# A change to a kernel

A Trainium2 kernel in Tile for eight cores. Each change is traced through the code before it is run; then its result is given, and at the end why.

## The inputs

From the reference program:

~~~python
kernel_name = 'mk_seq_postln_d2_jaxref_r8_f10104'
~~~

The reference program's inputs, by name, type and shape, before any split over the cores:

~~~text
L0_attn_hidden_states: bfloat16 [2, 1024, 256]
L0_attn_Wqkv_w: bfloat16 [4096, 256]
L0_attn_Wqkv_b: bfloat16 [4096]
L0_attn_lambda_q1: bfloat16 [128]
L0_attn_lambda_k1: bfloat16 [128]
L0_attn_lambda_q2: bfloat16 [128]
L0_attn_lambda_k2: bfloat16 [128]
L0_attn_subln_w: bfloat16 [256]
L0_attn_out_w: bfloat16 [256, 2048]
L0_attn_out_b: bfloat16 [256]
L0_ffn_W1: bfloat16 [1024, 256]
L0_ffn_W2: bfloat16 [256, 1024]
L0_ffn_W3: bfloat16 [1024, 256]
L1_attn_Wq: bfloat16 [256, 256]
L1_attn_bq: bfloat16 [256]
L1_attn_Wk: bfloat16 [256, 256]
L1_attn_bk: bfloat16 [256]
L1_attn_Wv: bfloat16 [256, 256]
L1_attn_bv: bfloat16 [256]
L1_attn_Wo: bfloat16 [256, 256]
L1_attn_bo: bfloat16 [256]
L1_ffn_w12: bfloat16 [8, 256, 256]
L1_ffn_w3: bfloat16 [8, 256, 128]
L1_ffn_router_w: bfloat16 [8, 256]
L1_ffn_expert_bias: bfloat16 [8]
L1_ffn_sw1: bfloat16 [1024, 256]
L1_ffn_sw2: bfloat16 [1024, 256]
L1_ffn_sw3: bfloat16 [256, 1024]
~~~

## The kernel

This version passes the check below. Parts that the changes do not touch are left out, as marked.

~~~python
import math
import numpy as np
import concourse.bass as bass
from concourse import mybir
from concourse.libnrt import (
    PhysicalAddress,
    get_dma_mask_from_physical,
    logical_to_physical_core_id,
)
BF = mybir.dt.bfloat16
HF = mybir.dt.float16
F32 = mybir.dt.float32
AF = mybir.ActivationFunctionType
ALU = mybir.AluOpType
AX = mybir.AxisListType
POOL = mybir.EngineType.Pool
LAMBDA_INIT = 0.8 - 0.6 * math.exp(-0.3)
EPS = 1e-5
SHIFT = 24.0
STEEP = 3
GROUPS = [list(range(8))]
def input_shard_spec():
    return {
        "L0_attn_hidden_states": ("core_a", None, None),
        "L0_attn_out_w": (None, ("core_b", "hbm")),
    }
def _slopes():
    start = 2 ** (-(2 ** (-(math.log2(16) - 3))))
    return np.array([start * start**i for i in range(16)], dtype=np.float32)
def _bf16(a):
    u = np.asarray(a, np.float32).view(np.uint32).astype(np.uint64)
    u = (u + 0x7FFF + ((u >> 16) & 1)) & 0xFFFF0000
    return u.astype(np.uint32).view(np.float32)
def _rank_targets(arm, ranks, per):
    lg0 = arm.logical - arm.logical % 8
# ... lines 36 to 40 left out
        free = get_dma_mask_from_physical(me, pd) & ~taken
# ... lines 42 to 47 left out
    return out
def _transfer(pa, mask, sem, src, dst):
    return bass.RemoteDMATransfer(
        dma_engine_mask=mask,
        srcs=[src],
        dsts=[bass.Dst(dst, rid=pa.rid, pnc=pa.pnc, write_sem=sem)],
        alu_op=bass.HOSTGEN_ALU_COPY,
    )
def _tables(nc):
    sl = _slopes()
    s_hi = sl.astype(np.float16).astype(np.float32)
    s_lo = sl - s_hi
    p = np.arange(128)
    tok = 4 * (p % 32) + p // 32
    eye = np.eye(128, dtype=np.float32)
    mask0 = (p[:, None] <= tok[None, :]).astype(np.float32)
    pc = np.array([[bin(a & b).count("1") & 1 for b in range(128)] for a in range(128)])
    had = (1.0 - 2.0 * pc).astype(np.float32)
    spread = np.zeros((2, 128, 128), np.float32)
    for par in range(2):
        for hr in range(4):
            for d in range(16):
                spread[par, 16 * (4 * par + hr) + d, 32 * hr + d] = 1.0
    kconst = np.zeros((128, 8, 128), np.float32)
    for hr in range(4):
        kconst[32 * hr + 16] = 1.0
        kconst[32 * hr + 17] = kconst[32 * hr + 18] = 128 * np.arange(8)[:, None] + tok[None, :]
    hmask = np.zeros((128, 4), np.float32)
    for hr in range(4):
        hmask[32 * hr : 32 * hr + 32, hr] = 1.0
    iota8 = np.tile(np.arange(8, dtype=np.float32), (128, 1))
    c_main = np.concatenate([eye, mask0, had], axis=1).astype(np.float16)
    c_late = np.concatenate([spread[0], spread[1], kconst.reshape(128, 1024), hmask, iota8], axis=1).astype(np.float16)
    c_safe = np.zeros((4, 128, 640), np.float32)
    c_dyn = np.zeros((4, 128, 1024 + 384 + 64), np.float32)
    for c in range(4):
        qc = np.zeros((128, 4, 256), np.float32)
        for ht in range(4):
            for hr in range(4):
                h = 4 * ht + hr
                qc[32 * hr + 16, ht] = -sl[h] * (4 * np.arange(256) + c) - SHIFT
                qc[32 * hr + 17, ht] = s_hi[h]
                qc[32 * hr + 18, ht] = s_lo[h]
        keys = (128 * np.arange(4)[:, None] + tok[None, :]).reshape(512)
        c_safe[c, :, 0:512] = keys[None, :] <= 4 * p[:, None] + c
        c_safe[c, :, 512:] = mask0.T
        m1 = np.ones((128, 384), np.float32)
        dm = (tok[:, None] <= 4 * np.arange(32)[None, :] + c).astype(np.float32)
        for c0 in (0, 160, 256, 352):
            m1[:, c0 : c0 + 32] = dm
        m1[:, 128:160] = m1[:, 320:352] = 0.0
        c_dyn[c, :, 0:1024] = qc.reshape(128, 1024)
        c_dyn[c, :, 1024:1408] = m1
        c_dyn[c, :, 1408:1440] = -30000.0
        c_dyn[c, :, 1440:] = 30000.0 * (dm - 1.0)
    d_main = nc.inline_tensor(c_main, name="c_main")
    d_late = nc.inline_tensor(c_late, name="c_late")
    d_dyn = nc.inline_tensor(np.concatenate(list(c_dyn), axis=0).astype(np.float16), name="c_dyn")
    d_safe = nc.inline_tensor(np.concatenate(list(c_safe), axis=0).astype(np.float16), name="c_safe")
    return d_main, d_late, d_dyn, d_safe
def _run(tc, ins, out, tables, good, safe):
    from contextlib import ExitStack
    nc = tc.nc
    x = ins["L0_attn_hidden_states"]
    d_main, d_late, d_dyn, d_safe = tables
    with ExitStack() as es:
        wp = es.enter_context(tc.sbuf_pool(name="wp", bufs=1))
        sm = es.enter_context(tc.sbuf_pool(name="sm", bufs=3))
        wk = es.enter_context(tc.sbuf_pool(name="wk", bufs=2))
        l0_stack = ExitStack()
        l0 = l0_stack.enter_context(tc.sbuf_pool(name="l0", bufs=1))
        l0_psum = ExitStack()
        pS = es.enter_context(tc.psum_pool(name="pS", bufs=2))
        pO = l0_psum.enter_context(tc.psum_pool(name="pO", bufs=4))
        def S_tile():
            return pS.tile([128, 2, 512], F32, name="ps_s", tag="s")
        pool = {}
        def O_tile():
            return pool["o"].tile([128, 512], F32, name="ps_o", tag="o")
        def R_tile():
            return pool["r"].tile([128, 512], F32, name="ps_o", tag=pool["t"])
        pool["o"], pool["x"], pool["r"], pool["t"] = pO, pO, pO, "o"
        T = nc.sync.dma_start_transpose
        wq = ins["L0_attn_Wqkv_w"]
        xT = [l0.tile([128, 2, 512], BF, name=f"xT{t}") for t in range(2)]
        wkT = l0.tile([128, 2, 256], BF, name="wkT")
        wqT = l0.tile([128, 2, 512], BF, name="wqT")
        wvT = l0.tile([128, 2, 256], BF, name="wvT")
        outwT = l0.tile([128, 4, 256], BF, name="outwT")
        w1T = wp.tile([128, 2, 1024], BF, name="w1T")
        w3T = wp.tile([128, 2, 1024], BF, name="w3T")
        w2T = l0.tile([128, 8, 256], BF, name="w2T")
        sw1T = wp.tile([128, 2, 1024], BF, name="sw1T")
        sw2T = wp.tile([128, 2, 1024], BF, name="sw2T")
        sw3T = wp.tile([128, 8, 256], BF, name="sw3T")
        w12T = wp.tile([128, 2, 2048], BF, name="w12T")
        we3T = wp.tile([128, 1, 2048], BF, name="we3T")
# ... lines 145 to 159 left out
        D = nc.sync.dma_start
        G = nc.gpsimd.dma_start
        g_po = nc.gpsimd.partition_id() % 4
        bq_ = ins["L0_attn_Wqkv_b"]
        qkvb = wp.tile([128, 6], BF, name="qkvb")
        G(out=qkvb[:, 4:6], in_=bq_[bass.ds(g_po * 256 + 2048, 256)].rearrange("(h p) -> p h", p=128))
        G(out=qkvb[:, 0:4], in_=bq_[bass.ds(g_po * 512, 512)].rearrange("(h p) -> p h", p=128))
        ct = wp.tile([128, 384], HF, name="ct")
        G(ct[:], d_main[:, :])
        ident, m0, hadt = (ct[:, 128 * i : 128 * i + 128] for i in range(3))
        vb = wp.tile([128, 256], BF, name="vb")
        G(out=vb[:], in_=bq_[bass.ds(g_po * 256 + 3072, 256)].partition_broadcast(128))
        lamt = wp.tile([128, 4], BF, name="lamt")
        for i, n in enumerate(["q1", "k1", "q2", "k2"]):
            G(out=lamt[:, i : i + 1], in_=ins["L0_attn_lambda_" + n][:].unsqueeze(1))
        subw = wp.tile([128, 2], BF, name="subw")
        G(out=subw[:], in_=ins["L0_attn_subln_w"][:].rearrange("(a p) -> p a", p=128))
        xown = wp.tile([128, 2, 256], BF, name="xown")
        xv = x[0, :, :].rearrange("(t j c) d -> j t (c d)", t=2, c=4)
        G(out=xown[:], in_=xv[:, :, bass.ds(g_po * 256, 256)])
        outb = wp.tile([128, 256], BF, name="outb")
        G(out=outb[:], in_=ins["L0_attn_out_b"][:].partition_broadcast(128))
        cl = wp.tile([128, 256 + 1024 + 12], HF, name="cl")
        G(out=cl[:], in_=d_late[:, :])
        cd = wp.tile([128, 1472], HF, name="cd")
        G(cd[:], d_dyn[bass.ds(g_po * 128, 128), :])
        wqr = wp.tile([128, 2, 256], BF, name="wqr")
        wkr = wp.tile([128, 2, 256], BF, name="wkr")
        wvr = wp.tile([128, 2, 256], BF, name="wvr")
        wor = wp.tile([128, 2, 256], BF, name="wor")
        for f, t_, n in ((G, wqr, "Wq"), (G, wkr, "Wk"), (D, wvr, "Wv"), (D, wor, "Wo")):
            f(out=t_[:], in_=ins["L1_attn_" + n][:, :].rearrange("(a p) n -> p a n", p=128))
        bqk = wp.tile([128, 6], BF, name="bqk")
        for i, n in enumerate(("bq", "bk", "bv")):
            D(out=bqk[:, 2 * i : 2 * i + 2], in_=ins["L1_attn_" + n][:].rearrange("(a p) -> p a", p=128))
        bo = wp.tile([128, 256], BF, name="bo")
        D(out=bo[:], in_=ins["L1_attn_bo"][:].partition_broadcast(128))
        rwT = wp.tile([128, 2, 8], BF, name="rwT")
        for a in range(2):
            D(out=rwT[:, a, :], in_=ins["L1_ffn_router_w"][:, 128 * a : 128 * a + 128].rearrange("e p -> p e"))
        eb = wp.tile([128, 8], BF, name="eb")
        D(out=eb[:], in_=ins["L1_ffn_expert_bias"][:].partition_broadcast(128))
        v1 = [wp.tile([128, 4, 16, 17], HF, name=f"v1{t}") for t in range(2)]
        onesf = wp.tile([128, 128], F32, name="onesf")
        nc.vector.memset(onesf[:], 1.0)
        warm = wp.tile([128, 512], BF, name="warm")
        nc.vector.memset(warm[:], 0.0)
        wps = S_tile()
        for _ in range(9):
            nc.tensor.matmul(wps[:, 0, :], lhsT=warm[:, 0:128], rhs=warm[:], start=True, stop=True)
        warm1 = wp.tile([128, 1], BF, name="warm1")
        nc.vector.memset(warm1[:], 1.0)
        if safe:
            cs = wp.tile([128, 640], HF, name="cs")
            D(out=cs[:], in_=d_safe[bass.ds(g_sp * 128, 128), :])
            hide = wp.tile([128, 640], F32, name="hide")
            nc.vector.tensor_scalar(out=hide[:], in0=cs[:], scalar1=1.0, scalar2=3e38, op0=ALU.subtract, op1=ALU.mult)
            identf = wp.tile([128, 128], F32, name="identf")
            nc.vector.tensor_copy(identf[:], ident)
            nm1 = [wp.tile([1, 16, 128], F32, name="nm1")] * 2
        nhalf = wp.tile([128, 1], F32, name="nhalf")
        nc.vector.memset(nhalf[:], -0.5)
        epst = wp.tile([128, 1], F32, name="epst")
# ... lines 223 to 225 left out
        def rsqrt_eps(var, eps, mul=1.0):
            v = sm.tile([128, 1], F32, name="rs_v")
            nc.vector.tensor_scalar(out=v[:], in0=var, scalar1=16.0 * mul, scalar2=16.0 * eps, op0=ALU.mult, op1=ALU.add)
            v4 = sm.tile([128, 1], F32, name="rs_v4")
            nc.vector.tensor_scalar(out=v4[:], in0=var, scalar1=4.0 * mul, scalar2=4.0 * eps, op0=ALU.mult, op1=ALU.add)
            y = sm.tile([128, 1], F32, name="rs_y")
            nc.vector.tensor_scalar(
# ... lines 233 to 235 left out
            for w in (v, v4):
                q = sm.tile([128, 1], F32, name="rs_q")
                nc.vector.scalar_tensor_tensor(out=q[:], in0=y[:], scalar=w[:], in1=y[:], op0=ALU.mult, op1=ALU.mult)
                z = sm.tile([128, 1], F32, name="rs_y")
                nc.vector.scalar_tensor_tensor(out=z[:], in0=q[:], scalar=3.0, in1=y[:], op0=ALU.subtract, op1=ALU.mult)
                y = z
            return y
        def layernorm(dst, ps, mul=1.0, on_pool=True):
            st = sm.tile([128, 6], F32, name="ln_st")
            nc.vector.bn_stats(out=st[:], in_=ps)
            mv = sm.tile([128, 2], F32, name="ln_mv")
            nc.vector.bn_aggr(out=mv[:], in_=st[:])
            eps = EPS / mul**2
            if on_pool:
                v = sm.tile([128, 1], F32, name="ln_v")
                nc.vector.tensor_scalar(out=v[:], in0=mv[:, 1:2], scalar1=eps, scalar2=None, op0=ALU.add)
                rs = sm.tile([128, 1], F32, name="ln_rs")
                nc.gpsimd.tensor_tensor(out=rs[:], in0=v[:], in1=nhalf[:], op=ALU.pow)
            else:
                rs = rsqrt_eps(mv[:, 1:2], eps)
            nc.vector.tensor_scalar(out=dst, in0=ps, scalar1=mv[:, 0:1], scalar2=rs[:], op0=ALU.subtract, op1=ALU.mult)
        def fill(n):
            ps = S_tile()
            for _ in range(n):
                nc.tensor.matmul(ps[:, 0, :], lhsT=warm[:, 0:128], rhs=warm[:], start=True, stop=True)
        def transposed(src, dst):
            tp = pool["x"].tile([128, 2, 128], HF, name="tp", tag=pool["t"])
            for e in range(2):
                nc.tensor.transpose(tp[:, e, :], src[:, 128 * e : 128 * e + 128], ident)
            nc.scalar.copy(dst, tp[:])
        r1 = [wp.tile([128, 4, 256], HF, name=f"r1{t}") for t in range(2)]
        G2 = [wp.tile([128, 4, 2, 128], HF, name=f"G2{t}") for t in range(2)]
        ev = [wp.tile([128, 8, 264], BF, name=f"ev{t}") for t in range(2)]
        qkvbf = wp.tile([128, 6], F32, name="qkvbf")
        nc.vector.tensor_copy(qkvbf[:], qkvb[:])
        qT = [l0.tile([128, 4, 512], BF, name=f"qT{t}") for t in range(2)]
        kT = [l0.tile([128, 2, 512], BF, name=f"kT{t}") for t in range(2)]
        va = [l0.tile([128, 4, 258], BF, name=f"va{t}") for t in range(2)]
        for t in range(2):
            nc.vector.memset(va[t][:, :, 256:258], 1.0)
        def evac(dst, src, bcol, on_act):
            if on_act:
                nc.scalar.activation(dst, src, AF.Identity, bias=qkvbf[:, bcol : bcol + 1])
            else:
                nc.vector.tensor_scalar(out=dst, in0=src, scalar1=qkvbf[:, bcol : bcol + 1], scalar2=None, op0=ALU.add)
        def proj_k(qb):
            for m in range(2):
                ps = O_tile()
                for a in range(2):
                    nc.tensor.matmul(ps[:], lhsT=wkT[:, a, 128 * m : 128 * m + 128], rhs=xT[qb][:, a, :], start=a == 0, stop=a == 1)
                evac(kT[qb][:, m, :], ps[:], 4 + m, qb == 0 and m == 1)
            yield
        def proj_q(qb, hp):
# ... lines 289 to 301 left out
        def proj_v(qb, ih):
# ... lines 303 to 307 left out
            nc.vector.tensor_tensor(
                out=va[qb][:, 2 * ih : 2 * ih + 2, 0:256],
                in0=ps[:].rearrange("p (m d) -> p m d", m=2),
                in1=vb[:].unsqueeze(1).broadcast_to([128, 2, 256]),
                op=ALU.add,
            )
# ... lines 314 to 317 left out
        def row_max(ps, mx, k, n, diag, cover):
            tmp = sm.tile([128, 512], F32, name="mtmp", bufs=2)
            w = cover.shape[-1]
            nc.vector.tensor_tensor(out=tmp[:, 0:w], in0=diag, in1=cover, op=ALU.add)
            nc.vector.tensor_reduce(out=mx[:, k : k + 1], in_=tmp[:, 0:w], axis=AX.X, op=ALU.max)
            if n:
                m2 = sm.tile([128, 1], F32, name="m2")
                nc.vector.tensor_reduce(out=m2[:], in_=ps[:, 0:n], axis=AX.X, op=ALU.max)
                nc.vector.tensor_tensor(out=mx[:, k : k + 1], in0=mx[:, k : k + 1], in1=m2[:], op=ALU.max)
        def to_row(dst, col):
            ng = sm.tile([128, 1], F32, name="ng")
            nc.vector.tensor_scalar(out=ng[:], in0=col, scalar1=-1.0, scalar2=None, op0=ALU.mult)
            pr = R_tile()
            nc.tensor.matmul(pr[0:1, 0:128], lhsT=ng[:], rhs=identf[:], start=True, stop=True)
            nc.vector.tensor_copy(dst, pr[0:1, 0:128])
        def l0_max(qb, hp):
            nm = l0.tile([1, 2, 512], F32, name="nm", bufs=2)
            nm0[qb, hp] = nm
            for m in range(2):
                mx = sm.tile([128, 4], F32, name="mx0")
                for k in range(4):
                    ps = S_tile()
                    for b in range(qb + 1):
                        nc.tensor.matmul(ps[:, b, :], lhsT=qT[qb][:, 2 * hp + m, 128 * k : 128 * k + 128], rhs=kT[b][:, m, :], start=True, stop=True)
                    n = 512 * qb + 128 * k
                    pf = ps[:].rearrange("p b n -> p (b n)")
                    row_max(pf, mx, k, n, pf[:, n : n + 128], hide[:, 512:640])
                    to_row(nm[0:1, m, 128 * k : 128 * k + 128], mx[:, k : k + 1])
        def score(qb, hp, kt):
            if True:
                if safe and kt == 0:
                    l0_max(qb, hp)
                c0 = max(0, 128 * kt - 512 * qb)
                pt = l0.tile([128, 2, 512], BF, name="pt", bufs=14)
                pts[qb, hp, kt] = pt
                ps = S_tile()
                for m in range(2):
                    nc.tensor.matmul(
                        ps[:, m, c0:512],
                        lhsT=kT[kt // 4][:, m, 128 * (kt % 4) : 128 * (kt % 4) + 128],
                        rhs=qT[qb][:, 2 * hp + m, c0:512],
                        start=True,
                        stop=not safe,
                    )
                    if safe:
                        nc.tensor.matmul(ps[:, m, c0:512], lhsT=onesf[0:1, :], rhs=nm0[qb, hp][0:1, m, c0:512], start=False, stop=True)
                if safe:
                    nc.vector.tensor_scalar(out=ps[:, :, c0:512], in0=ps[:, :, c0:512], scalar1=0.0, scalar2=None, op0=ALU.min)
                nc.scalar.activation(pt[:, :, c0:512], ps[:, :, c0:512], AF.Exp, scale=scale)
                yield
                if 128 * kt >= 512 * qb:
                    nc.vector.tensor_tensor(
                        out=pt[:, :, c0 : c0 + 128],
                        in0=pt[:, :, c0 : c0 + 128],
                        in1=m0.unsqueeze(1).broadcast_to([128, 2, 128]),
                        op=ALU.mult,
                    )
        nlam = wp.tile([128, 1], F32, name="nlam")
        rl = wp.tile([128, 64], F32, name="rl")
        rlall = rl[:, 0:32].rearrange("p (i h m) -> p i h m", h=2, m=2)
        okc = wp.tile([128, 1], F32, name="okc")
        oTs = {}
        def pv(i, hp):
            qb, col = i // 4, 128 * (i % 4)
            o = []
            for m in (1, 0):
# ... lines 384 to 394 left out
                if m == 1:
                    t2 = sm.tile([128, 256], F32, name="t2")
                    nc.vector.tensor_scalar(out=t2[:], in0=om[:, 0:256], scalar1=rlall[:, i, hp, 1:2], scalar2=nlam[:], op0=ALU.mult, op1=ALU.mult)
            od = sm.tile([128, 256], F32, name="od")
            nc.vector.scalar_tensor_tensor(out=od[:], in0=o[1][:, 0:256], scalar=rlall[:, i, hp, 0:1], in1=t2[:], op0=ALU.mult, op1=ALU.subtract)
            yield
            sq = sm.tile([128, 256], BF, name="sq")
            ss = sm.tile([128, 1], F32, name="ss")
            nc.scalar.activation(sq[:], od[:], AF.Square, accum_out=ss[:])
            rr = sm.tile([128, 1], F32, name="rr")
            lg = sm.tile([128, 1], F32, name="lg")
            nc.scalar.activation(lg[:], ss[:], AF.Ln, scale=1.0 / 256, bias=epst[:])
            nc.scalar.activation(rr[:], lg[:], AF.Exp, scale=-0.5)
            ob = sm.tile([128, 256], HF, name="ob")
# ... lines 409 to 411 left out
            if (i, 0) not in oTs:
                oTs[i, 0] = l0.tile([128, 4, 128], HF, name="oTs", bufs=5)
            transposed(ob, oTs[i, 0][:, 2 * hp : 2 * hp + 2, :])
            if hp:
                yield
                op = pool["x"].tile([128, 256], F32, name="op", tag=pool["t"])
# ... lines 418 to 422 left out
        snd = l0.tile([128, 8, 256], HF, name="snd")
        owT = l0.tile([128, 4, 256], HF, name="owT")
        es.enter_context(tc.manual_schedule(engines={POOL, mybir.EngineType.PE, mybir.EngineType.Activation, mybir.EngineType.DVE}))
        bA = l0.tile([128, 8, 256], HF, name="bA")
        bB = l0.tile([128, 8, 256], HF, name="bB")
        w2h = wp.tile([128, 8, 256], HF, name="w2h")
# ... lines 429 to 437 left out
        def butterfly(n):
            for o_, a_, b_, op in steps[:n]:
                nc.gpsimd.tensor_tensor(out=o_, in0=a_, in1=b_, op=op)
            del steps[:n]
        def fold_w2(a):
            ps = O_tile()
            nc.tensor.matmul(ps[:], lhsT=hadt, rhs=cur[:, 2 * a : 2 * a + 2, :], start=True, stop=True)
            wv, pv_ = w2h[:, 2 * a : 2 * a + 2, :], ps[:].rearrange("p (a b) -> p a b", a=2)
            if a % 2:
                nc.vector.tensor_scalar(out=wv, in0=pv_, scalar1=1.0 / 32, scalar2=None, op0=ALU.mult)
            else:
                nc.scalar.activation(wv, pv_, AF.Copy, scale=1.0 / 32)
        def enter():
            for n_, t_ in enumerate((xT[0], xT[1], wkT, wqT, wvT, outwT, w1T, w3T, w2T, sw1T, sw2T, sw3T, w12T, we3T)):
                nc.gpsimd.tensor_copy(r1[0][0:1, 0, n_ : n_ + 1], t_[0:1, 0, 0:1])
            return es.enter_context(
                tc.collective(replica_groups=GROUPS, shared_outs=[r1[0][:], r1[1][:], G2[0][:], G2[1][:], ev[0][:], ev[1][:]], sems=6)
            )
        def group_send(make):
            for arm in tc.SwitchCoreId([POOL], n=128):
                me = arm.logical % 8
                b0 = me - me % 4
                tg = _rank_targets(arm, range(b0, b0 + 4), 4)
                for pieces in make(me % 4):
                    cc.remote_dma_fused([_transfer(pa, m, sem.sem, src(r % 4), dst) for r, pa, m in tg for sem, src, dst in [pieces]])
        def send_partial(i):
            def make(me):
                yield (
                    cc.sems[i // 4],
                    lambda r: snd[32 * r : 32 * r + 32, i, :],
                    r1[i // 4][32 * (i % 4) : 32 * (i % 4) + 32, me, :],
                )
            group_send(make)
        qkb = wp.tile([128, 2, 4], F32, name="qkb")
        qcb = wp.tile([128, 4, 256], F32, name="qcb")
        bvob = wp.tile([128, 256], F32, name="bvob")
        def l1_qcb():
            for ht in range(4):
                nc.gpsimd.tensor_tensor(out=qcb[:, ht, :], in0=cd[:, 256 * ht : 256 * ht + 256], in1=qkb[:, 0, ht : ht + 1].broadcast_to([128, 256]), op=ALU.add)
        def l1_constants():
            for par in range(2):
                ps = pool["x"].tile([128, 4], F32, name="ps_b", tag=pool["t"])
                nc.tensor.matmul(ps[:], lhsT=cl[:, 128 * par : 128 * par + 128], rhs=bqk[:, 0:4], start=True, stop=True)
                nc.vector.tensor_copy(qkb[:, :, par::2], ps[:].rearrange("p (n a) -> p n a", n=2))
            nc.vector.tensor_scalar(out=qkb[:, 0, :], in0=qkb[:, 0, :], scalar1=0.25, scalar2=None, op0=ALU.mult)
            l1_qcb()
            bvr = wp.tile([128, 2, 128], BF, name="bvr")
            nc.vector.tensor_copy(bvr[:], bqk[:, 4:6].unsqueeze(2).broadcast_to([128, 2, 128]))
            yield
            pb = pool["x"].tile([128, 256], F32, name="ps_bv", tag=pool["t"])
# ... lines 488 to 490 left out
        wqp = wp.tile([128, 2, 16, 32], BF, name="wqp")
        wkp = wp.tile([128, 2, 16, 32], BF, name="wkp")
        xob = wp.tile([128, 2, 256], HF, name="xob")
        hmf = wp.tile([128, 12], F32, name="hmf")
        kc = cl[:, 256:1280]
        P_ = nc.gpsimd
# ... lines 497 to 504 left out
        for t in range(2):
            prep.append((P_.memset, v1[t][:], 1.0))
        def l1_prep(n):
            for f, *args in prep[:n]:
                f(*args)
            del prep[:n]
        def lambdas():
            lp = wp.tile([128, 2], F32, name="lp")
            lv = lamt[:].rearrange("p (a b) -> p a b", b=2)
            nc.gpsimd.tensor_tensor(out=lp[:].unsqueeze(2), in0=lv[:, :, 0:1], in1=lv[:, :, 1:2], op=ALU.mult)
            lps = pool["x"].tile([128, 2], F32, name="lps", tag=pool["t"])
            nc.tensor.matmul(lps[:], lhsT=onesf[:], rhs=lp[:], start=True, stop=True)
            le = wp.tile([128, 2], F32, name="le")
            nc.scalar.activation(le[:], lps[:], AF.Exp)
            nc.gpsimd.tensor_scalar(out=nlam[:], in0=le[:, 0:1], scalar1=le[:, 1:2], scalar2=LAMBDA_INIT, op0=ALU.subtract, op1=ALU.add)
            subs = wp.tile([128, 2], F32, name="subs")
            nc.gpsimd.tensor_scalar(out=subs[:], in0=subw[:], scalar1=1.0 - LAMBDA_INIT, scalar2=None, op0=ALU.mult)
            for c in range(4):
                nc.gpsimd.tensor_scalar(out=owT[:, c, :], in0=outwT[:, c, :], scalar1=subs[:, c % 2 : c % 2 + 1], scalar2=None, op0=ALU.mult)
        last = {}
        x2b = [None, None]
        x2T = [None, None]
        def ffn_round(h_out, gw, uw, xin, cw=None):
            ps = S_tile()
            for n, w in ((0, gw), (1, uw)):
                for j in range(4):
                    for a in range(2):
                        nc.tensor.matmul(ps[:, n, 128 * j : 128 * j + 128], lhsT=w(j, a), rhs=xin[:, a, :], start=a == 0, stop=a == 1)
            sg = wk.tile([128, 512], HF, name="sg")
            nc.scalar.activation(sg[:], ps[:, 0, :], AF.Silu)
            yield
            if cw is not None:
                nc.vector.tensor_tensor(out=sg[:], in0=sg[:], in1=cw, op=ALU.mult)
            nc.vector.tensor_tensor(out=h_out.rearrange("p j t -> p (j t)"), in0=ps[:, 1, :], in1=sg[:], op=ALU.mult)
        x1, x1T, hT, x2 = {}, {}, {}, {}
        held = {0}
        def ffn0(t):
            ps = O_tile()[:, 0:256]
            nc.tensor.matmul(ps, lhsT=ident, rhs=xob[:, t, :], start=True, stop=False)
            for s in range(4):
                nc.tensor.matmul(ps, lhsT=ident, rhs=r1[t][:, s, :], start=False, stop=s == 3)
            x1[t] = wk.tile([128, 256], HF, name="x1")
            if t:
                fill(9)
            layernorm(x1[t][:], ps)
            yield
            yield
            x1T[t] = wk.tile([128, 2, 128], HF, name="x1T")
            transposed(x1[t], x1T[t][:])
            yield
            while t in held:
                yield
            hT[t] = wk.tile([128, 8, 128], HF, name="hT")
            rounds = [
                ffn_round(
                    hT[t][:, 4 * k : 4 * k + 4, :],
                    lambda j, a, k=k: w1T[:, a, 512 * k + 128 * j : 512 * k + 128 * j + 128],
                    lambda j, a, k=k: w3T[:, a, 512 * k + 128 * j : 512 * k + 128 * j + 128],
                    x1T[t],
                )
                for k in range(2)
            ]
            next(rounds[0])
            yield
            next(rounds[1])
            next(rounds[0], None)
            yield
            next(rounds[1], None)
            yield
            ps = R_tile()[:, 0:256]
            nc.tensor.matmul(ps, lhsT=ident, rhs=x1[t][:], start=True, stop=False)
            for j in range(8):
                nc.tensor.matmul(ps, lhsT=hT[t][:, j, :], rhs=w2h[:, j, :], start=False, stop=j == 7)
            x2[t] = wk.tile([128, 256], HF, name="x2")
            layernorm(x2[t][:], ps)
            yield
            yield
            x2T[t] = wp.tile([128, 2, 128], HF, name=f"x2T{t}")
            transposed(x2[t], x2T[t][:])
            yield
            share(t)
        def share(t):
            x2b[t] = wp.tile([128, 256], HF, name=f"x2b{t}")
            def make(me):
                yield (cc.sems[2 + t], lambda r: x2T[t][:], G2[t][:, me, :, :])
            group_send(make)
            nc.gpsimd.tensor_tensor(out=x2b[t][:], in0=x2[t][:], in1=bvob[:], op=ALU.add)
            cc.wait_inc(cc.sems[2 + t], 16, acquire=[G2[t][:]], expected_ns=3500)
        active = []
        back = []
        def tick(*new, first=(), late=()):
            for g in late:
                back.append(g)
                active.append(g)
            order = [*first, *[g for g in active if g not in back], *new, *[g for g in active if g in back]]
            for g in order:
                if next(g, g) is g:
                    if g in active:
                        active.remove(g)
                elif g not in active:
                    active.append(g)
        def call(f, *args):
            f(*args)
            yield
        def send_first():
            for i in range(4):
                send_partial(i)
            cc.wait_inc(cc.sems[0], 64, acquire=[r1[0][:]])
            butterfly(14)
# ... lines 614 to 657 left out
        l0_stack.close()
        pool["o"] = es.enter_context(tc.psum_pool(name="pO2", bufs=2, reuse_waits="tile"))
        pool["x"] = es.enter_context(tc.psum_pool(name="pX2", bufs=2, reuse_waits="tile"))
        pool["r"], pool["t"] = pool["x"], "x"
        l1 = es.enter_context(tc.sbuf_pool(name="l1", bufs=1, reuse_waits="tile"))
        q2m = [l1.tile([128, 4, 4, 128], HF, name=f"q2m{t}") for t in range(2)]
        k1 = [l1.tile([128, 4, 512], HF, name=f"k1{t}") for t in range(2)]
        def l1_q(t):
            ps = pool["x"].tile([128, 512], F32, name="ps_q", tag=pool["t"])
# ... lines 667 to 672 left out
            q2 = l1.tile([128, 4, 128], HF, name="q2", bufs=2)
            nc.vector.scalar_tensor_tensor(
                out=q2[:], in0=ps[:].rearrange("p (h j) -> p h j", h=4), scalar=0.25, in1=qcb[:, :, 128 * t : 128 * t + 128], op0=ALU.mult, op1=ALU.add
            )
            for hr in range(4):
                if t and hr >= 2:
                    nc.gpsimd.tensor_tensor(out=q2m[t][:, hr], in0=q2[:], in1=hmf[:, hr : hr + 1].unsqueeze(2).broadcast_to([128, 4, 128]), op=ALU.mult)
                else:
                    nc.vector.tensor_scalar(out=q2m[t][:, hr], in0=q2[:], scalar1=hmf[:, hr : hr + 1], scalar2=None, op0=ALU.mult)
        def l1_kv(t):
            G3 = l1.tile([128, 2, 512], HF, name="G3", bufs=2)
# ... lines 684 to 689 left out
            def k_part(ht):
                ps = R_tile()
                on_act = t == 0 and ht in (1, 2)
                for a in range(2):
                    nc.tensor.matmul(ps[:], lhsT=wkp[:, a, 4 * ht : 4 * ht + 4, :], rhs=G3[:, a, :], start=a == 0, stop=a == 1 and not on_act)
                if on_act:
                    nc.tensor.matmul(ps[:], lhsT=ident, rhs=kc[:, 512 * t : 512 * t + 512], start=False, stop=True)
                    nc.scalar.activation(k1[t][:, ht, :], ps[:], AF.Identity, bias=qkb[:, 1, ht : ht + 1])
                else:
                    nc.vector.scalar_tensor_tensor(
                        out=k1[t][:, ht, :], in0=ps[:], scalar=qkb[:, 1, ht : ht + 1], in1=kc[:, 512 * t : 512 * t + 512], op0=ALU.add, op1=ALU.add
                    )
            def v_part(kp):
                ps = R_tile()
                for j in range(2):
                    kt = 2 * kp + j
                    for a in range(2):
                        nc.tensor.matmul(ps[:, 256 * j : 256 * j + 256], lhsT=G3[:, a, 128 * kt : 128 * kt + 128], rhs=wvr[:, a, :], start=a == 0, stop=a == 1)
                nc.scalar.copy(v1[t][:, 2 * kp : 2 * kp + 2, :, 0:16], ps[:].rearrange("p (j h d) -> p j h d", j=2, d=16))
            k_part(0)
            yield
            v_part(0)
            v_part(1)
            yield
            for ht in range(1, 4):
                k_part(ht)
                yield
        starts, lows = (0, 128, 256, 320), (0, 0, 64, 64)
        mk1 = cd[:, 1024:1408]
        onT = [l1.tile([128, 2, 128], HF, name=f"onT{t}") for t in range(2)]
        rcall = [rl[:, 32 + 16 * t : 48 + 16 * t] for t in range(2)]
        def masked(dst, n):
            m = mk1 if n == 1 else mk1.unsqueeze(1).broadcast_to([128, n, 384])
            nc.vector.tensor_tensor(out=dst, in0=dst, in1=m, op=ALU.mult)
        def l1_score(ps, t, kh, h, base):
            ht, hr = divmod(h, 4)
            for kk in range(4):
                lo = lows[kk] if kh == t else 0
                c0 = base + (starts[kk] if kh == t else 128 * kk)
                nc.tensor.matmul(
                    ps[:, c0 : c0 + 128 - lo], lhsT=k1[kh][:, ht, 128 * kk : 128 * kk + 128], rhs=q2m[t][:, hr, ht, lo:128], start=True, stop=not safe and (kh != t or h >= STEEP)
                )
                if safe:
                    nc.tensor.matmul(ps[:, c0 : c0 + 128 - lo], lhsT=onesf[0:1, :], rhs=nm1[t][0:1, h, lo:128], start=False, stop=True)
                elif kh == t and h < STEEP:
                    n_ = 64 if kk % 2 else 32
                    nc.tensor.matmul(ps[:, c0 : c0 + n_], lhsT=ident, rhs=cd[:, 1472 - n_ : 1472], start=False, stop=True)
        def l1_pv(ot, t, kh, hh, pt, last):
            for k2 in range(2):
                for n in range(2):
                    h = 2 * hh + n
                    for kk in (2 * k2, 2 * k2 + 1):
                        lo = lows[kk] if kh == t else 0
                        c0 = starts[kk] if kh == t else 128 * kk
                        nc.tensor.matmul(
                            ot[lo:128, 17 * h : 17 * h + 17],
                            lhsT=pt[:, n, c0 : c0 + 128 - lo],
                            rhs=v1[kh][:, kk, h, :],
                            start=False,
                            stop=last and h == 15 and kk == 3,
                            skip_group_check=True,
                        )
        def l1_norm(ot, t):
            ov = ot[:, 0:272].rearrange("p (h w) -> p h w", w=17)
            nc.vector.reciprocal(rcall[t].unsqueeze(2), ov[:, :, 16:17])
            on = l1.tile([128, 256], HF, name="on", bufs=2)
            nc.vector.tensor_tensor(
                out=on[:].rearrange("p (h d) -> p h d", d=16), in0=ov[:, :, 0:16], in1=rcall[t].unsqueeze(2).broadcast_to([128, 16, 16]), op=ALU.mult
            )
            yield
            transposed(on, onT[t][:])
        def l1_max(t, h):
            ht, hr = divmod(h, 4)
            ps = S_tile()
            for b in range(t + 1):
                nc.tensor.matmul(ps[:, b, :], lhsT=q2m[t][:, hr, ht, :], rhs=k1[b][:, ht, :], start=True, stop=True)
            mx = sm.tile([128, 1], F32, name="mx1")
            row_max(ps[:, 0, :], mx, 0, 512 * t, ps[:, t, :], hide[:, 0:512])
            to_row(nm1[t][0:1, h, :], mx[:])
        def attend(t, kh, ots, first, last, hh):
            w = 384 if kh == t else 512
            if first and hh == 0:
                ots.append(O_tile())
                nc.tensor.matmul(ots[0][:, 0:272], lhsT=warm[:, 0:128], rhs=warm[:, 0:272], start=True, stop=False, skip_group_check=True)
            if safe and first:
                l1_max(t, 2 * hh)
                l1_max(t, 2 * hh + 1)
            ps = S_tile()
            fill_n = 256 if kh == t else 128
            nc.tensor.matmul(ps[:, 0, 0:fill_n], lhsT=warm[:, 0:128], rhs=warm[:, 0:fill_n], start=True, stop=True)
            for n in range(2):
                l1_score(ps[:, n, :], t, kh, 2 * hh + n, 0)
            if safe:
                nc.vector.tensor_scalar(out=ps[:, :, 0:w], in0=ps[:, :, 0:w], scalar1=0.0, scalar2=None, op0=ALU.min)
            pt = l1.tile([128, 2, 512], BF, name="p1", bufs=4)
            nc.scalar.activation(pt[:, :, 0:w], ps[:, :, 0:w], AF.Exp)
            yield
            if kh == t:
                masked(pt[:, :, 0:384], 2)
            yield
            l1_pv(ots[0], t, kh, hh, pt, last)
            if last and hh == 7:
                yield from l1_norm(ots[0], t)
        x3 = [l1.tile([128, 256], HF, name=f"x3{t}") for t in range(2)]
        x3T = [l1.tile([128, 2, 128], HF, name=f"x3T{t}") for t in range(2)]
        cb = [l1.tile([128, 8], HF, name=f"cb{t}") for t in range(2)]
        def l1_out(t):
            ps = pool["x"].tile([128, 256], F32, name="ps_r", tag=pool["t"])
            nc.tensor.matmul(ps[:], lhsT=ident, rhs=x2b[t][:], start=True, stop=False)
            for a in range(2):
                nc.tensor.matmul(ps[:], lhsT=onT[t][:, a, :], rhs=wor[:, a, :], start=False, stop=a == 1)
            layernorm(x3[t][:], ps[:])
            yield
            yield
            transposed(x3[t], x3T[t][:])
            yield
            pl = pool["x"].tile([128, 8], F32, name="ps_rt", tag=pool["t"])
            for a in range(2):
                nc.tensor.matmul(pl[:], lhsT=x3T[t][:, a, :], rhs=rwT[:, a, :], start=a == 0, stop=a == 1)
            sc = sm.tile([128, 8], F32, name="sc")
            nc.scalar.activation(sc[:], pl[:], AF.Tanh, scale=0.5)
            nc.vector.tensor_scalar(out=sc[:], in0=sc[:], scalar1=0.5, scalar2=0.5, op0=ALU.mult, op1=ALU.add)
            se = sm.tile([128, 8], F32, name="se")
            nc.vector.tensor_tensor(out=se[:], in0=sc[:], in1=eb[:], op=ALU.add)
            mx = sm.tile([128, 8], F32, name="mx")
            mi = sm.tile([128, 8], mybir.dt.uint32, name="mi")
            nc.vector.max_with_indices(out_max=mx[:], out_indices=mi[:], in_=se[:])
            yield
            mf = sm.tile([128, 8], F32, name="mf")
            nc.vector.tensor_copy(mf[:], mi[:])
            k0 = sm.tile([128, 8], F32, name="k0")
            nc.vector.scalar_tensor_tensor(out=k0[:], in0=hmf[:, 4:12], scalar=mf[:, 0:1], in1=sc[:], op0=ALU.is_equal, op1=ALU.mult)
            k1_ = sm.tile([128, 8], F32, name="k1_")
            nc.vector.scalar_tensor_tensor(out=k1_[:], in0=hmf[:, 4:12], scalar=mf[:, 1:2], in1=sc[:], op0=ALU.is_equal, op1=ALU.mult)
            yield
            nc.vector.tensor_tensor(out=k0[:], in0=k0[:], in1=k1_[:], op=ALU.add)
            su = sm.tile([128, 1], F32, name="su")
            nc.vector.reduce_sum(su[:], k0[:], axis=AX.X)
            nc.vector.tensor_scalar(out=su[:], in0=su[:], scalar1=1e-9, scalar2=None, op0=ALU.add)
            nc.vector.reciprocal(su[:], su[:])
            nc.vector.tensor_scalar(out=cb[t][:], in0=k0[:], scalar1=su[:], scalar2=None, op0=ALU.mult)
            cbb[t] = l1.tile([128, 8, 128], HF, name="cbb", bufs=2)
            nc.gpsimd.tensor_copy(cbb[t][:], cb[t][:].unsqueeze(2).broadcast_to([128, 8, 128]))
        h1 = [l1.tile([128, 16, 128], HF, name=f"h1{t}") for t in range(2)]
        def ffn1_shared(t, k):
            yield from ffn_round(
                h1[t][:, 4 * k : 4 * k + 4, :],
                lambda j, a: sw1T[:, a, 512 * k + 128 * j : 512 * k + 128 * j + 128],
                lambda j, a: sw2T[:, a, 512 * k + 128 * j : 512 * k + 128 * j + 128],
                x3T[t],
            )
        cbb = {}
        def ffn1_routed(t, k):
            cps = O_tile()
            for j in range(4):
                nc.tensor.matmul(cps[:, 128 * j : 128 * j + 128], lhsT=cbb[t][:, 4 * k + j, :], rhs=ident, start=True, stop=True)
            cws = l1.tile([128, 512], HF, name="cws", bufs=2)
            nc.scalar.copy(cws[:], cps[:])
# ... lines 848 to 853 left out
            )
        def ffn1_down(t):
            py = O_tile()
            nc.tensor.matmul(py[:, 0:256], lhsT=ident, rhs=x3[t][:], start=True, stop=False)
            for j in range(16):
                rhs = sw3T[:, j, :] if j < 8 else we3T[:, 0, 256 * (j - 8) : 256 * (j - 8) + 256]
                nc.tensor.matmul(py[:, 0:256], lhsT=h1[t][:, j, :], rhs=rhs, start=False, stop=j == 15)
            fin = wp.tile([128, 264], BF, name=f"fin{t}")
            layernorm(fin[:, 0:256], py[:, 0:256])
            if t == 0:
                nc.vector.tensor_copy(fin[:, 256:264], okc[:].broadcast_to([128, 8]))
            else:
                nc.vector.memset(fin[:, 256:264], 1.0)
            inc = cc.remote_dma_broadcast_einops(ev[t][:], fin[:], remote_sem=cc.sems[4 + t], repeat="R p d -> S p R d")
            cc.wait_inc(cc.sems[4 + t], inc, acquire=[ev[t][:]])
            for b in range(2):
                ovw = out[b, 512 * t : 512 * t + 512, :].rearrange("(j c) d -> j c d", c=4)
                nc.sync.dma_start(out=ovw, in_=ev[t][:, 4 * b : 4 * b + 4, 0:256])
        ot0, ot1 = [], []
        tick()
        f1 = ffn0(1)
        tick(f1)
        tick(late=[l1_q(0)])
        tick()
        tick()
        tick()
        nc.scalar.preload_act_table_set("exp_and_others")
        tick(l1_kv(0))
        back.append(f1)
        if safe:
            while active:
                tick()
        tick()
        for hh in range(8):
            tick(*([l1_q(1)] if hh == 4 else []), first=[attend(0, 0, ot0, True, True, hh)])
        if safe:
            while active:
                tick()
            tick(l1_kv(1))
            while active:
                tick()
        for hh in range(8):
            tick(*{1: [] if safe else [l1_kv(1)], 3: [l1_out(0)]}.get(hh, []), first=[attend(1, 0, ot1, True, False, hh)])
        for hh in range(8):
            tick(first=[attend(1, 1, ot1, False, True, hh)])
        nc.scalar.preload_act_table_set("silu_and_others")
        tick()
# ... lines 901 to 913 left out
        lim = sm.tile([128, 64], F32, name="lim")
        nc.vector.tensor_scalar(out=lim[:], in0=rl[:], scalar1=1e-30, scalar2=1e30, op0=ALU.max, op1=ALU.min)
        nc.vector.tensor_tensor(out=lim[:], in0=lim[:], in1=rl[:], op=ALU.is_equal)
        nc.vector.tensor_reduce(out=okc[:], in_=lim[:], axis=AX.X, op=ALU.min)
        while active:
            tick()
# ... lines 920 to 923 left out
        pc_ = pool["x"].tile([1, 8], F32, name="ps_f", tag="x")
        nc.tensor.matmul(pc_[:], lhsT=warm1[:], rhs=ev[0][:, :, 256:257].rearrange("p r o -> p (r o)"), start=True, stop=True)
        cnt = sm.tile([1, 1], F32, name="cnt")
        nc.vector.reduce_sum(cnt[:], pc_[:], axis=AX.X)
        nc.vector.tensor_copy(good[:], cnt[:])
def kernel(tc, ins, outs):
    nc = tc.nc
    tables = _tables(nc)
    with tc.sbuf_pool(name="keep", bufs=1) as keep:
        good = keep.tile([1, 1], mybir.dt.int32, name="good")
        _run(tc, ins, outs[0], tables, good, False)
        count = nc.values_load(good[:], min_val=0, max_val=1024)
        with tc.If(count < 1024):
            _run(tc, ins, outs[0], tables, good, True)
~~~

## The check

Each version is built for the chip and then run in the instruction-level simulator with its race detector on. The run must end, and the outputs must be finite and agree with the reference within bounds. A version can fail by a data race, a semaphore race, a deadlock, NaN or inf, wrong values, a read of memory that it has not written, or a refusal by the build. The simulator fills memory that was never written with NaN and refuses most reads of bytes that still belong to an earlier tile. Tile gives a tile its slot at its first write; tiles of one tag take their slots in the order in which the code first writes them, while other ready work may be reordered; a deadlock over slots is found when the kernel is built.

## Change 1, to the kernel above

~~~diff
--- before.py
+++ after.py
@@ -91,13 +91,10 @@
         keys = (128 * np.arange(4)[:, None] + tok[None, :]).reshape(512)
         c_safe[c, :, 0:512] = keys[None, :] <= 4 * p[:, None] + c
         c_safe[c, :, 512:] = mask0.T
-        m1 = np.ones((128, 384), np.float32)
         dm = (tok[:, None] <= 4 * np.arange(32)[None, :] + c).astype(np.float32)
-        for c0 in (0, 160, 256, 352):
-            m1[:, c0 : c0 + 32] = dm
-        m1[:, 128:160] = m1[:, 320:352] = 0.0
+        m1 = np.concatenate([dm, np.ones((128, 32)), np.zeros((128, 32)), dm], axis=1)
         c_dyn[c, :, 0:1024] = qc.reshape(128, 1024)
-        c_dyn[c, :, 1024:1408] = m1
+        c_dyn[c, :, 1024:1152] = m1
         c_dyn[c, :, 1408:1440] = -30000.0
         c_dyn[c, :, 1440:] = 30000.0 * (dm - 1.0)
     d_main = nc.inline_tensor(c_main, name="c_main")
@@ -715,12 +712,15 @@
                 k_part(ht)
                 yield
         starts, lows = (0, 128, 256, 320), (0, 0, 64, 64)
-        mk1 = cd[:, 1024:1408]
+        mk1 = cd[:, 1024:1152].rearrange("p (b w) -> p b w", b=2)
         onT = [l1.tile([128, 2, 128], HF, name=f"onT{t}") for t in range(2)]
         rcall = [rl[:, 32 + 16 * t : 48 + 16 * t] for t in range(2)]
-        def masked(dst, n):
-            m = mk1 if n == 1 else mk1.unsqueeze(1).broadcast_to([128, n, 384])
-            nc.vector.tensor_tensor(out=dst, in0=dst, in1=m, op=ALU.mult)
+        def masked(pt, pz):
+            m = mk1.unsqueeze(1).broadcast_to([128, 2, 2, 64])
+            ab = pt[:, :, 0:256].rearrange("p n (b w) -> p n b w", b=2)[:, :, :, 0:64]
+            cd_ = pt[:, :, 256:384].rearrange("p n (b w) -> p n b w", b=2)
+            nc.vector.tensor_tensor(out=ab, in0=ab, in1=m, op=ALU.mult)
+            nc.vector.tensor_tensor(out=pz[:].rearrange("p n (b w) -> p n b w", b=2)[:, :, :, 64:128], in0=cd_, in1=m, op=ALU.mult)
         def l1_score(ps, t, kh, h, base):
             ht, hr = divmod(h, 4)
             for kk in range(4):
@@ -734,21 +734,19 @@
                 elif kh == t and h < STEEP:
                     n_ = 64 if kk % 2 else 32
                     nc.tensor.matmul(ps[:, c0 : c0 + n_], lhsT=ident, rhs=cd[:, 1472 - n_ : 1472], start=False, stop=True)
-        def l1_pv(ot, t, kh, hh, pt, last):
-            for k2 in range(2):
-                for n in range(2):
-                    h = 2 * hh + n
-                    for kk in (2 * k2, 2 * k2 + 1):
-                        lo = lows[kk] if kh == t else 0
-                        c0 = starts[kk] if kh == t else 128 * kk
-                        nc.tensor.matmul(
-                            ot[lo:128, 17 * h : 17 * h + 17],
-                            lhsT=pt[:, n, c0 : c0 + 128 - lo],
-                            rhs=v1[kh][:, kk, h, :],
-                            start=False,
-                            stop=last and h == 15 and kk == 3,
-                            skip_group_check=True,
-                        )
+        def l1_pv(ot, t, kh, hh, pt, pz, last):
+            for n in range(2):
+                h = 2 * hh + n
+                for kk in range(4):
+                    w_ = pz[:, n, 128 * kk - 256 : 128 * kk - 128] if kh == t and kk >= 2 else pt[:, n, 128 * kk : 128 * kk + 128]
+                    nc.tensor.matmul(
+                        ot[:, 17 * h : 17 * h + 17],
+                        lhsT=w_,
+                        rhs=v1[kh][:, kk, h, :],
+                        start=False,
+                        stop=last and h == 15 and kk == 3,
+                        skip_group_check=True,
+                    )
         def l1_norm(ot, t):
             ov = ot[:, 0:272].rearrange("p (h w) -> p h w", w=17)
             nc.vector.reciprocal(rcall[t].unsqueeze(2), ov[:, :, 16:17])
@@ -775,19 +773,18 @@
                 l1_max(t, 2 * hh)
                 l1_max(t, 2 * hh + 1)
             ps = S_tile()
-            fill_n = 256 if kh == t else 128
-            nc.tensor.matmul(ps[:, 0, 0:fill_n], lhsT=warm[:, 0:128], rhs=warm[:, 0:fill_n], start=True, stop=True)
             for n in range(2):
                 l1_score(ps[:, n, :], t, kh, 2 * hh + n, 0)
             if safe:
                 nc.vector.tensor_scalar(out=ps[:, :, 0:w], in0=ps[:, :, 0:w], scalar1=0.0, scalar2=None, op0=ALU.min)
+            pz = pzs[hh % 4]
             pt = l1.tile([128, 2, 512], BF, name="p1", bufs=4)
             nc.scalar.activation(pt[:, :, 0:w], ps[:, :, 0:w], AF.Exp)
             yield
             if kh == t:
-                masked(pt[:, :, 0:384], 2)
-            yield
-            l1_pv(ots[0], t, kh, hh, pt, last)
+                masked(pt, pz)
+            yield
+            l1_pv(ots[0], t, kh, hh, pt, pz, last)
             if last and hh == 7:
                 yield from l1_norm(ots[0], t)
         x3 = [l1.tile([128, 256], HF, name=f"x3{t}") for t in range(2)]
@@ -869,6 +866,9 @@
             for b in range(2):
                 ovw = out[b, 512 * t : 512 * t + 512, :].rearrange("(j c) d -> j c d", c=4)
                 nc.sync.dma_start(out=ovw, in_=ev[t][:, 4 * b : 4 * b + 4, 0:256])
+        pzs = [l1.tile([128, 2, 256], BF, name=f"pz{i}") for i in range(4)]
+        for p_ in pzs:
+            nc.gpsimd.memset(p_[:], 0.0)
         ot0, ot1 = [], []
         tick()
         f1 = ffn0(1)
~~~

### Trace

1. Hunks in order.
   - Hunk 1: in `_tables` the mask `m1` shrinks from 384 to 128 columns, `c_dyn[c, :, 1024:1152]`. Columns 1152:1408 stay zero.
   - Hunk 2: `mk1` becomes a [128, 2, 64] view of `cd`. `masked` takes `pt` and a new tile `pz`, and issues two DVE multiplies.
   - Hunk 3: `l1_pv` loops n then kk, writes all 128 partitions of `ot`, and takes weights for kk 2 and 3 of a diagonal block from `pz`.
   - Hunk 4: `attend` drops the dummy matmul into `ps`, picks `pzs[hh % 4]` and passes it on.
   - Hunk 5: four `pz0..pz3` tiles in `l1`, [128, 2, 256] BF, each cleared by a GpSimd memset before the hunk's `tick()`.

2. Mask build. `np.concatenate([dm, np.ones((128, 32)), np.zeros((128, 32)), dm], axis=1)` has width 4·32 = 128, which matches 1024:1152. The float64 result is stored into a float32 array and then cast to float16, and its values are 0 and 1. The `cd` tile keeps 1472 columns, and 1408:1472, the steep-head bias, is untouched. With b=2 the view gives block 0 = [dm, ones] and block 1 = [zeros, dm].

3. Does the short mask equal the old one? The old mask by key tile, with starts 0, 128, 256, 320 and lows 0, 0, 64, 64, was as follows.
   - kk=0: dm on queries 0:32, ones on 32:128.
   - kk=1: zeros on 0:32, dm on 32:64, ones on 64:128.
   - kk=2 (queries 64:128): dm, then ones.
   - kk=3 (queries 64:128): zeros, then dm.

   The new `ab` is columns 0:64 and 128:192 of each head. Column 0:64 takes [dm, ones] and 128:192 takes [zeros, dm]. Columns 64:128 and 192:256 are left alone, where the old mask was one. `cd_` is 256:320 by [dm, ones] and 320:384 by [zeros, dm]. All four agree element by element.

4. Where does the second product land? `pz[:].rearrange("p n (b w) -> p n b w", b=2)[:, :, :, 64:128]` puts kk=2 at columns 64:128 and kk=3 at 192:256 of each head. `l1_pv` reads `pz[:, n, 128 * kk - 256 : 128 * kk - 128]`: kk=2 gives 0:128 and kk=3 gives 128:256. Weight column j is query j, so queries 0:63 get the cleared half and 64:127 the masked product. That matches the old `ot[64:128]` output, with zeros added to partitions 0:63. For kk 0 and 1, `pt[:, n, 128 * kk : 128 * kk + 128]` matches starts 0 and 128. For kh != t (t=1, kh=0) all four kk read 0:512, all of it written since w = 512.

5. Is anything unwritten read? On a diagonal block Exp writes `pt[:, :, 0:384]`. Readers take 0:256 in `l1_pv` and 256:384 in `masked`, and 384:512 is never read there. The scores fill PSUM 0:128, 128:256, 256:320 and 320:384, so w=384 is covered without the removed dummy. Columns 0:64 and 128:192 of `pz` come only from `nc.gpsimd.memset(p_[:], 0.0)`, which covers the whole tile and is traced before any `attend`. `masked` never writes those columns, so they stay zero over every reuse. The contribution is 0 times `v1`, whose data columns are finite and whose last column is one.

6. Operand legality. `ab` has the free pattern n step 512, b step 128, w 64: three free dimensions. The mask operand has n step 0, b step 64, w. The Trainium skill, in its page on DVE scalar operands and state, gives the tensor-tensor layout as three 3-D patterns. Its SBUF page says partitions come from dim 0 with a separate channel count, so three free dimensions fit. Everything is in SBUF from partition 0, so no input starts in another quadrant. bf16 with an fp16 mask is an ordinary conversion to fp32 inside the engine. In-place `ab` uses the same pattern for input and output. The memset is an SBUF write on GpSimd, with no PSUM operand.

7. PSUM accumulation in `ot`. The zeroing matmul `ots[0][:, 0:272]` with `start=True` covers all 128 partitions and columns 0:272, setting the bits there. Every PV matmul then has `start=False`. Writing the full 128 partitions instead of 64:128 only adds on bits already set. The highest column is 17·15+17 = 272. The stop at h=15, kk=3 is the last instruction with n=1 and kk=3. The new order changes only the rounding order of sums.

8. Does dropping the dummy matmul in `ps[:, 0, ...]` break the score groups? It had `start=True, stop=True` and every score matmul opens with `start=True`. For h < STEEP the bias matmul with `start=False` follows directly on the same columns, before the next kk clears the bank bits. In the safe pass the `nm1` matmul likewise follows its own score. Nothing accumulated on the dummy. The first score matmul now becomes the slot's first write and carries its wait on the prior reader.

9. Rotation of `pz`. `attend(0,0,...,hh)` uses slot hh % 4. In the usual tick order the scores of hh come at its tick, `masked` one tick later, `l1_pv` two later. Slot 0: hh=0 is multiplied in the tick of hh=1 and read by PE in the tick of hh=2. hh=4 writes it in the tick of hh=5. Middle trip hh=3 uses slot 3, read at the tick of hh=5 and rewritten for hh=7 one tick after hh=7. The last use in block (0,0) is slot 3, rewritten in block (1,1) after the eight ticks of (1,0). The tiles are ordinary pool tiles, so DVE-after-PE reuse and DVE-after-Pool clearing get semaphores from tracked accesses. Reads are traced before the overwriting write, so no cycle forms.

10. Space. The growth is 4·1024 B = 4 KiB per partition in `l1`, opened after `l0_stack.close()`. Printed `l0` tiles include 28 KiB of `pt`, 8 of `qT`, 4 each of `kT`, `xT`, `w2T`, `snd`, `bA` and `bB`, 5 of `oTs` and more: above 70 KiB. Printed `l1`: 8 each for `q2m`, `k1`, `p1` and `h1`, 4 each for `G3` and `cbb`, small ones, and 4 for `pz`, near 52 KiB. `l1` stays below what `l0` occupied.

11. Can the early memset deadlock or race on `l0` bytes? It is on the Pool queue in code order, directly after the `l1` helper definitions. It may have to wait for the readers of the `l0` tiles it replaces. Those were traced before the close, so everything it waits for is earlier in code order. Pool, PE, ACT and DVE are in manual code order, so no earlier work depends on the memset. The lines around the close (614 to 657) are left out. The printed generator `ffn0` and the function `share` that it calls, which run later, use `wp`, `wk` and `sm` tiles.

12. Names. `pzs` is assigned in `_run` before the first call of `attend`. `masked` and `l1_pv` have one printed caller each, both updated. In the safe pass `_run` builds its own `pzs`. The left-out parts of `l1_kv`, `l1_out` and `l1_q` show no use of the changed names in their printed lines.

13. Weighing. No fault is found. The riskiest new access is the PE read of the never-multiplied half of `pz`. It closes with `nc.gpsimd.memset(p_[:], 0.0)` and the write confined to `64:128`. The remaining doubt is the earlier first write into recycled `l0` space. The forecast is that the version passes.

Verdict before the run: it passes the check (chance of passing: 86 in 100).

### Result

The version passed the check.

## Why change 1 passed

A near version was refused by the build:

~~~text
AssertionError: matmul: the stationary operand (lhsT) lowers to [[1152, 128], [128, 2], [1, 64]], which must be a [K, M] pattern with exactly one free dimension (got 3 dims including the partition dim); slice or rearrange lhsT so its free dims merge (the compiler back end: "RHS AP can only have one free dimension")
~~~

From that version to this one (the hunks that bear on the fault; one other is left out):

~~~diff
--- before.py
+++ after.py
@@ -715,11 +712,14 @@
                 k_part(ht)
                 yield
-        starts, lows = (128, 256, 0, 64), (0, 0, 64, 64)
-        mk1 = cd[:, 1024:1408]
+        starts, lows = (0, 128, 256, 320), (0, 0, 64, 64)
+        mk1 = cd[:, 1024:1152].rearrange("p (b w) -> p b w", b=2)
         onT = [l1.tile([128, 2, 128], HF, name=f"onT{t}") for t in range(2)]
         rcall = [rl[:, 32 + 16 * t : 48 + 16 * t] for t in range(2)]
-        def masked(dst, n):
-            m = mk1 if n == 1 else mk1.unsqueeze(1).broadcast_to([128, n, 384])
-            nc.vector.tensor_tensor(out=dst, in0=dst, in1=m, op=ALU.mult)
+        def masked(pt, pz):
+            m = mk1.unsqueeze(1).broadcast_to([128, 2, 2, 64])
+            ab = pt[:, :, 0:256].rearrange("p n (b w) -> p n b w", b=2)[:, :, :, 0:64]
+            cd_ = pt[:, :, 256:384].rearrange("p n (b w) -> p n b w", b=2)
+            nc.vector.tensor_tensor(out=ab, in0=ab, in1=m, op=ALU.mult)
+            nc.vector.tensor_tensor(out=pz[:].rearrange("p n (b w) -> p n b w", b=2)[:, :, :, 64:128], in0=cd_, in1=m, op=ALU.mult)
         def l1_score(ps, t, kh, h, base):
             ht, hr = divmod(h, 4)
@@ -735,23 +735,17 @@
                     n_ = 64 if kk % 2 else 32
                     nc.tensor.matmul(ps[:, c0 : c0 + n_], lhsT=ident, rhs=cd[:, 1472 - n_ : 1472], start=False, stop=True)
-        def l1_pv(ot, t, kh, hh, pt, last):
-            for k2 in range(2):
-                for n in range(2):
-                    h = 2 * hh + n
-                    for kk in (2 * k2, 2 * k2 + 1):
-                        lo = lows[kk] if kh == t else 0
-                        c0 = 64 + (starts[kk] if kh == t else 128 * kk)
-                        if lo:
-                            w_ = pt[:, n, 0 : 2 * c0].rearrange("p (a b) -> p a b", a=2)[:, :, 0:64]
-                        else:
-                            w_ = pt[:, n, c0 : c0 + 128]
-                        nc.tensor.matmul(
-                            ot[:, 17 * h : 17 * h + 17],
-                            lhsT=w_,
-                            rhs=v1[kh][:, kk, h, :],
-                            start=False,
-                            stop=last and h == 15 and kk == 3,
-                            skip_group_check=True,
-                        )
+        def l1_pv(ot, t, kh, hh, pt, pz, last):
+            for n in range(2):
+                h = 2 * hh + n
+                for kk in range(4):
+                    w_ = pz[:, n, 128 * kk - 256 : 128 * kk - 128] if kh == t and kk >= 2 else pt[:, n, 128 * kk : 128 * kk + 128]
+                    nc.tensor.matmul(
+                        ot[:, 17 * h : 17 * h + 17],
+                        lhsT=w_,
+                        rhs=v1[kh][:, kk, h, :],
+                        start=False,
+                        stop=last and h == 15 and kk == 3,
+                        skip_group_check=True,
+                    )
         def l1_norm(ot, t):
             ov = ot[:, 0:272].rearrange("p (h w) -> p h w", w=17)
@@ -784,11 +778,12 @@
             if safe:
                 nc.vector.tensor_scalar(out=ps[:, :, 0:w], in0=ps[:, :, 0:w], scalar1=0.0, scalar2=None, op0=ALU.min)
-            pt = p1[hh % 4]
-            nc.scalar.activation(pt[:, :, 64 : 64 + w], ps[:, :, 0:w], AF.Exp)
+            pz = pzs[hh % 4]
+            pt = l1.tile([128, 2, 512], BF, name="p1", bufs=4)
+            nc.scalar.activation(pt[:, :, 0:w], ps[:, :, 0:w], AF.Exp)
             yield
             if kh == t:
-                masked(pt[:, :, 64:448], 2)
-            yield
-            l1_pv(ots[0], t, kh, hh, pt, last)
+                masked(pt, pz)
+            yield
+            l1_pv(ots[0], t, kh, hh, pt, pz, last)
             if last and hh == 7:
                 yield from l1_norm(ots[0], t)
@@ -872,7 +867,7 @@
                 ovw = out[b, 512 * t : 512 * t + 512, :].rearrange("(j c) d -> j c d", c=4)
                 nc.sync.dma_start(out=ovw, in_=ev[t][:, 4 * b : 4 * b + 4, 0:256])
-        p1 = [l1.tile([128, 2, 576], BF, name=f"p1{i}") for i in range(4)]
-        for p_ in p1:
-            nc.gpsimd.memset(p_[:, :, 0:64], 0.0)
+        pzs = [l1.tile([128, 2, 256], BF, name=f"pz{i}") for i in range(4)]
+        for p_ in pzs:
+            nc.gpsimd.memset(p_[:], 0.0)
         ot0, ot1 = [], []
         tick()
~~~

The change could most easily have broken at the PE weights for kk 2 and 3 of a diagonal block, where a zero half must sit beside a 64-column masked half and all 128 output partitions are written.

The near version kept the zeros in columns 0:64 of each `p1` head and reached both halves with `pt[:, n, 0 : 2 * c0].rearrange("p (a b) -> p a b", a=2)[:, :, 0:64]`. With `starts` (128, 256, 0, 64), kk=2 has c0 = 64, so its two runs of 64 touch and merge. kk=3 has c0 = 128, which leaves runs 128 apart. That is the message's `[[1152, 128], [128, 2], [1, 64]]`, where the row is 2·576 = 1152.

The deciding rule comes from the message: `lhsT` must have exactly one free dimension.

Here DVE places the masked product beside the zeros, in columns 64:128 and 192:256 of `pz`. `w_ = pz[:, n, 128 * kk - 256 : 128 * kk - 128]` is then one run, 0:128 or 128:256. The split pattern remains only on DVE operands, as at most three free dimensions. The zero halves come from `nc.gpsimd.memset(p_[:], 0.0)`, and `masked` writes only `64:128` of each block, so they survive reuse.

The trace in hindsight. The forecast was right. Step 4 decided it: it worked out the contiguous weight ranges 0:128 and 128:256 and where the zero half lies. It did not name the one-free-dimension rule for `lhsT`, and step 6 tested operand shapes for DVE and the memset only, so the near version's fault was avoided in its numbers but not asked about.

Two sentences of the trace are false, and neither bears on the verdict. Step 7 ends by saying that the new loop order changes the rounding order of sums. In both versions each head's columns take kk 0, 1, 2, 3 in that order, and different heads write different columns, so no element's order of sums changes. Step 12 speaks of left-out parts of `l1_out`, which is printed whole.

Step 11 rested on left-out lines around `l0_stack.close()`, and step 12 on the unseen parts of `l1_kv` and `l1_q`. The result settles step 13's open doubt, the early memset into recycled `l0` space, as far as the build and the simulator go. No run on a chip is shown.

To carry over. When a change joins two column runs into a matmul's stationary operand, work out the lowered pattern for every loop index: runs that merge at one index, as at kk=2, may stay apart at the next and give `lhsT` a second free dimension.
